# A change to a kernel

A Trainium2 kernel in raw Bass. Each change is traced through the code before it is run; then its result is given, and at the end why.

## The inputs

The reference program's inputs, by name, type and shape:

~~~text
x: float32 [32, 128, 128]
ctx_768: float32 [32, 128, 96]
L0_xattn_ln1_g: float32 [128]
L0_xattn_ln1_b: float32 [128]
L0_xattn_Wq1: float32 [128, 1024]
L0_xattn_Wk1: float32 [128, 1024]
L0_xattn_Wv1: float32 [128, 1024]
L0_xattn_Wo1: float32 [1024, 128]
L0_xattn_bo1: float32 [128]
L0_xattn_ln2_g: float32 [128]
L0_xattn_ln2_b: float32 [128]
L0_xattn_Wq2: float32 [128, 1024]
L0_xattn_Wk2: float32 [96, 1024]
L0_xattn_Wv2: float32 [96, 1024]
L0_xattn_Wo2: float32 [1024, 128]
L0_xattn_bo2: float32 [128]
L0_xattn_ln3_g: float32 [128]
L0_xattn_ln3_b: float32 [128]
L0_xattn_Wp: float32 [128, 1024]
L0_xattn_bp: float32 [1024]
L0_xattn_Wf2: float32 [512, 128]
L0_xattn_bf2: float32 [128]
L1_xattn_Wq: float32 [128, 128]
L1_xattn_bq: float32 [128]
L1_xattn_Wk: float32 [96, 128]
L1_xattn_bk: float32 [128]
L1_xattn_Wv: float32 [96, 128]
L1_xattn_bv: float32 [128]
L1_xattn_Wo: float32 [128, 128]
L1_xattn_bo: float32 [128]
L1_xattn_ln_g: float32 [128]
L1_xattn_ln_b: float32 [128]
L1_xattn_W1: float32 [128, 512]
L1_xattn_b1: float32 [512]
L1_xattn_W2: float32 [512, 128]
L1_xattn_b2: float32 [128]
L2_xattn_Wq: float32 [128, 1024]
L2_xattn_Wk: float32 [96, 1024]
L2_xattn_Wv: float32 [96, 1024]
L2_xattn_Wo: float32 [1024, 128]
L2_xattn_bo: float32 [128]
L2_xattn_gamma: float32 [128]
L2_xattn_beta: float32 [128]
L3_xattn_Wq: float32 [128, 128]
L3_xattn_Wk: float32 [128, 96]
L3_xattn_Wv: float32 [128, 96]
L3_xattn_Wo: float32 [128, 128]
L3_xattn_bo: float32 [128]
~~~

## The kernel

This version passes the check below. Parts that the changes do not touch are left out, as marked.

~~~python
from contextlib import ExitStack
from dataclasses import dataclass
import concourse.bass as bass
from concourse import mybir
FP32 = mybir.dt.float32
ALU = mybir.AluOpType
ACT = mybir.ActivationFunctionType
AX = mybir.AxisListType
BATCHES, TOKENS, DIM = 32, 128, 128
CTX = 96
HEADS = 16
WIDE = 64
# ... lines 13 to 15 left out
FF_HIDDEN = 4 * DIM
BANK = 512
START_COUNT = 10
SLOT_HEADS = 8
# ... lines 20 to 36 left out
class At:
    def __init__(self, n, i=None):
        self.n, self.i = n, i
    def plus(self, k):
        return At(self.n + k, self.i)
    def times(self, per, k=0):
        if self.i is None:
            return per * self.n + k
        return self.i * per + (per * self.n + k)
    @property
    def index(self):
# ... lines 48 to 54 stand in the diff
        self.per_step = dict.fromkeys(seen, 0)
        for _, _, engine in order:
            self.per_step[engine] += 1
# ... lines 58 to 64 stand in the diff
                    self.at_fill.append((engine, seen[engine]))
    def count(self, name, at):
        base = self.nth[name, at.n]
        return base if at.i is None else at.i * self.per_step[self.engine[name]] + base
    def bank(self, name, at):
        return self.fill[name, at.n] % self.BANKS
    def before(self, name, at):
        n = self.fill[name, at.n] - self.BANKS
        if n < 0:
            return None
        engine, base = self.at_fill[n]
        return engine, (base if at.i is None else at.i * self.per_step[engine] + base)
def pipeline(engine, step, first, last, steady_first, steady_last, before_loop=lambda: None):
    count = (steady_last - steady_first + 1) // 2 * 2
    for t in range(first, steady_first):
        step(At(t))
    before_loop()
    with engine.Fori(0, count // 2) as turn:
        i = turn * 2
        step(At(steady_first, i))
        step(At(steady_first + 1, i))
    for t in range(steady_first + count, last + 1):
        step(At(t))
# ... lines 88 to 90 left out
def build(nc, a, out):
    ctx = ExitStack()
    with ctx:
        def sb(name, shape):
            return ctx.enter_context(nc.sbuf_tensor(name, shape, FP32))
        def sem(name):
            return ctx.enter_context(nc.semaphore(name))
        x = sb("x", [TOKENS, BATCHES, DIM])
        ctxT = sb("ctxT", [CTX + 1, BATCHES, TOKENS])
        ident = sb("ident", [128, 128])
        ones_row = CTX
        W = {}
# ... lines 103 to 105 left out
        for layer in ("L1", "L3"):
# ... lines 107 to 111 left out
        head_mask = sb("head_mask", [128, SLOT_HEADS])
        quad_mask = sb("quad_mask", [128, 4])
        wp = sb("wp", [DIM, 2 * FF_HIDDEN])
        wf2 = sb("wf2", [128, 4, DIM])
        w1 = sb("w1", [DIM, FF_HIDDEN])
        w2 = sb("w2", [128, 4, DIM])
        bp = sb("bp", [128, 8])
        b1 = sb("b1", [128, 4])
        norm = {n: (sb(f"{n}_g", [DIM, 1]), sb(f"{n}_b", [DIM, 1])) for n in ("ln1", "ln2", "ln3", "L1_ln", "L2_ln")}
# ... lines 121 to 126 stand in the diff
                W[layer, w] = first_layers.enter_context(nc.sbuf_tensor(f"{layer}_w{w}", shape, FP32))
        consts_ready = sem("consts_ready")
# ... lines 129 to 132 left out
        loaded = {g: sem(f"loaded_{g}") for g in groups}
        stored = sem("stored")
        loads = dict.fromkeys(loaded, 0)
        def load(queue, group, dst, src):
            loads[group] += 16
            queue.dma_start(dst, src).then_inc(loaded[group], 16)
# ... lines 139 to 167 left out
        def later_loads(sp, t):
# ... lines 169 to 209 left out
        def set_ones_row(pool, part):
            batches = slice(early * part, early * (part + 1))
            nc.gpsimd.memset(ctxT[ones_row:ones_row + 1, batches, :], 1.0).then_inc(ones_row_ready, 1)
            pool.wait_ge(ones_row_ready, part + 1)
        def set_masks(pool):
            nc.gpsimd.memset(head_mask[:, :], 1.0).then_inc(mask_ready, 1)
            steps = 1
# ... lines 217 to 227 left out
            pool.wait_ge(mask_ready, steps + 1)
        ALL = 16
        with nc.sbuf_tensor("ctx_rows", [TOKENS, BATCHES, CTX], FP32) as ctx_rows:
            with nc.allow_non_contiguous_dma(reason="a few hundred bias elements, once"):
                first = Layer("L0a", W["L0a", "q"], W["L0a", "k"], W["L0a", "v"], W["L0a", "o"], bias["L0a"],
                              scale=WIDE ** -0.5, kv_rows=DIM, norm=norm["ln1"], from_context=False,
                              norm_loaded=((loaded["ln1"], ALL * 2),),
# ... lines 235 to 237 left out
                second = Layer("L0b", W["L0b", "q"], W["L0b", "k"], W["L0b", "v"], W["L0b", "o"], bias["L0b"],
                               scale=WIDE ** -0.5, kv_rows=CTX, norm=norm["ln2"], norm_loaded=loaded_L0b,
                               qk_loaded=(loaded_L0b, ()), rest_loaded=loaded_L0b)
                setup = Setup(ctx_rows, ((loaded["ctx"], ALL),),
                              [(W["L3", w], W["L3", w + "T"], cols)
                               for w, cols in (("q", DIM), ("k", CTX), ("v", CTX), ("o", DIM))],
# ... lines 244 to 259 stand in the diff
        narrow = Layer("L3", W["L3", "qT"], W["L3", "kT"], W["L3", "vT"], W["L3", "oT"], bias["L3"],
                       scale=NARROW ** -0.5, kv_rows=CTX)
# ... lines 262 to 267 stand in the diff
    weights: list
# ... lines 269 to 275 stand in the diff
    SQUARES = TOKENS // SQUARE
    LANDED = 16 * SQUARES
    items = BATCHES * len(layers)
    first, last = -7, items
# ... lines 280 to 283 left out
    weights_step = items - 2
    by_pe = ((items - 2, 1), (items - 1, 0), (items - 1, 1))
    other_orders = {t: order[:8] + [(f"ctx{n}", 0, "act") for n in groups] + order[8:] for t, groups in turns.items()}
# ... lines 287 to 299 stand in the diff
        return at.n % BATCHES == 0 and at.i is None
    def batch(at):
        return at.times(1, -BATCHES * (at.n // BATCHES))
    with ExitStack() as ctx:
        def sb(tile, shape):
            return ctx.enter_context(nc.sbuf_tensor(f"{name}_{tile}", shape, FP32))
        def sem(signal):
            return ctx.enter_context(nc.semaphore(f"{name}_{signal}"))
        rows_h = sb("rows_h", [TOKENS, DIM])
        hT = sb("hT", [DIM, 2, 2, TOKENS])
# ... lines 310 to 318 left out
        stats = sb("stats", [TOKENS, 2, 6])
        wait_carrier = sb("wait_carrier", [TOKENS, 1])
        table_loader = sb("table_loader", [TOKENS, 1])
        moments = sb("moments", [TOKENS, 2, 2])
        var_eps = sb("var_eps", [TOKENS, 2, 1])
        rstd = sb("rstd", [TOKENS, 2, 1])
# ... lines 325 to 331 left out
        emptied = {"act": sem("ring_emptied_act"), "dve": sem("ring_emptied_dve")}
        stats_ready, moments_ready = sem("stats_ready"), sem("moments_ready")
        var_ready, rstd_ready = sem("var_ready"), sem("rstd_ready")
# ... lines 335 to 353 left out
        def bank(fill, at):
            return ring_banks[:, ring.bank(fill, at), :]
        def await_filled(engine, fill, at):
            engine.wait_ge(filled[ring.engine[fill]], ring.count(fill, at))
        def await_emptied(engine, fill, at):
            engine.wait_ge(emptied[ring.engine[fill]], ring.count(fill, at))
        def await_all(engine, ready):
            for semaphore, value in ready:
                engine.wait_ge(semaphore, value)
        def steps(engine, step, before_loop=lambda n: None):
# ... lines 364 to 417 left out
        def _(pe):
            keep_clock(nc, scores[:, 0, 0, 0, :], ident, START_COUNT)
            def start_fill(fill, at):
                before = ring.before(fill, at)
                if before:
                    pe.wait_ge(emptied[before[0]], before[1])
                return bank(fill, at)
            def filled_by(instruction, fill):
                instruction.then_inc(filled[ring.engine[fill]], 1)
# ... lines 427 to 500 left out
                filled_by(nc.tensor.transpose(start_fill("hT", at)[:, 0:TOKENS], rows_h[:, :], ident[:, :]), "hT")
# ... lines 502 to 510 left out
            def turn_context(at, n):
                if n == 0:
                    await_all(pe, setup.ctx_loaded)
# ... lines 514 to 518 left out
            def turn_weights(at):
                await_all(pe, setup.weights_loaded)
# ... lines 521 to 524 left out
            def step(t):
                if here(t, 2):
                    score(t.plus(2), 0)
                    score(t.plus(2), 1)
# ... lines 529 to 535 stand in the diff
                if here(t, 4):
                    queries_keys(t.plus(4), 0)
                    queries_keys(t.plus(4), 1)
                if t.i is None:
# ... lines 540 to 619 left out
        def _(dve):
# ... lines 621 to 651 left out
            def add_up(at):
                dve.wait_ge(exp_ready[1], at.times(1, 1))
                nc.vector.tensor_reduce(sums[:, :, 1, :], slot_probs(at, 1).rearrange("p (r i) k -> p r i k", r=2),
                                        AX.X, ALU.add).then_inc(sum_ready, 1)
# ... lines 656 to 663 left out
            def turn_squares(at, s):
# ... lines 665 to 667 left out
                nc.vector.transpose(squares[:, at.n % 2, :, SLOT_HEADS * s:SLOT_HEADS * (s + 1), :]
                                    .rearrange("p j h a -> p h j a"),
                                    slot_probs(at, s).rearrange("p h (j b) -> p h j b", b=SQUARE)
# ... lines 671 to 680 stand in the diff
                dve.wait_ge(x_bias_ready, at.times(1, 1))
                nc.vector.tensor_tensor(x[:, batch(at), :], bank("Wo", at)[:, 0:DIM], x_bias[:, at.n % 2, :],
                                        ALU.add).then_inc(emptied["dve"], 1)
            def turned_weights(at):
# ... lines 685 to 687 left out
                done.then_inc(emptied["dve"], 1)
            def turned_probs(at, n):
                await_filled(dve, f"T{n}", at)
                nc.vector.tensor_copy(turned_to(at, n), by_head(bank(f"T{n}", at))).then_inc(emptied["dve"], 1)
            def step(t):
                if here(t, 2):
# ... lines 694 to 700 stand in the diff
                if here(t, -1):
                    finish(t.plus(-1))
                if t.n == items - 3 and t.i is None:
# ... lines 704 to 707 left out
                if t.n == items - 1:
                    turned_probs(t, 2)
                if here(t, 1) and (t.i is not None or (t.n + 1, 1) not in by_pe):
# ... lines 711 to 719 stand in the diff
                    invert(t.plus(2), 1)
                if here(t, 2) and (t.i is not None or (t.n + 2, 0) not in by_pe):
                    turn_squares(t.plus(2), 0)
            def before_loop(n):
                if n == 0:
                    dve.wait_ge(*x_loaded["rest"])
            steps(dve, step, before_loop)
        @block.gpsimd
        def _(pool):
            def inverse_deviation(at):
                p = at.n % 2
                pool.wait_ge(moments_ready, at.times(1, 1))
                if at.n >= 2:
                    pool.wait_ge(rows_h_ready, at.times(1, -1))
                nc.gpsimd.tensor_tensor(var_eps[:, p, :], moments[:, p, 1:2], eps[:, :], ALU.add).then_inc(var_ready, 1)
# ... lines 735 to 744 left out
            def stage_context(at):
# ... lines 746 to 750 left out
                nc.gpsimd.tensor_copy(cT[:, at.n // 2 % 2, at.n % 2, :], ctxT[0:CTX, batch(at), :]).then_inc(cT_ready, 1)
            def divide(at, s):
                pool.wait_ge(inverted[s], at.times(1, 1))
                to = slot_probs(at, s).rearrange("p (r i) k -> p r i k", r=2)
                nc.gpsimd.tensor_tensor(to, to, inv_sum[:, :, s, :].unsqueeze(3)
                                        .to_broadcast([TOKENS, 2, GROUP, TOKENS]), ALU.mult).then_inc(divided, 1)
            def step(t):
                if here(t, 5) and layer_of(t.plus(5)).from_context:
                    stage_context(t.plus(5))
                if here(t, 1):
# ... lines 761 to 767 stand in the diff
                if t.i is None and t.n - min(turns) in range(4):
                    pool.wait_ge(divided, t.plus(2).times(2, 2))
                    setup.set_ones_row(pool, t.n - min(turns))
                if t.n == max(turns):
                    setup.set_masks(pool)
            def before_loop(n):
# ... lines 774 to 785 stand in the diff
    def here(at, lag):
        return 0 <= at.n + lag < BATCHES
    with ExitStack() as ctx:
        def sb(name, shape):
            return ctx.enter_context(nc.sbuf_tensor(f"{N.name}_{name}", shape, FP32))
        def sem(name):
            return ctx.enter_context(nc.semaphore(f"{N.name}_{name}"))
        rows_h = sb("rows_h", [TOKENS, DIM])
        hT = sb("hT", [DIM, 2, TOKENS])
# ... lines 795 to 801 left out
        oT = sb("oT", [128, TOKENS])
# ... lines 803 to 808 stand in the diff
        ring_banks = ctx.enter_context(nc.psum_tensor(f"{N.name}_ring", [128, Ring.BANKS, BANK], FP32))
        filled = {"act": sem("ring_filled_act"), "dve": sem("ring_filled_dve")}
        emptied = {"act": sem("ring_emptied_act"), "dve": sem("ring_emptied_dve")}
# ... lines 812 to 817 left out
        exp_ready = [sem("exp_ready_0"), sem("exp_ready_1")]
# ... lines 819 to 824 stand in the diff
        def await_filled(engine, name, at):
            engine.wait_ge(filled[ring.engine[name]], ring.count(name, at))
        def await_emptied(engine, name, at):
            engine.wait_ge(emptied[ring.engine[name]], ring.count(name, at))
        def steps(engine, step):
# ... lines 830 to 833 left out
        def _(pe):
            keep_clock(nc, scores[:, 0, 0, 0, :], ident, START_COUNT)
            for semaphore, value in waits:
                pe.wait_ge(semaphore, value)
            def start_fill(name, at):
                before = ring.before(name, at)
                if before:
                    pe.wait_ge(emptied[before[0]], before[1])
                return bank(name, at)
            def filled_by(instruction, name):
                instruction.then_inc(filled[ring.engine[name]], 1)
# ... lines 845 to 878 left out
            def weigh(name, at):
# ... lines 880 to 894 left out
                filled_by(last, name)
# ... lines 896 to 901 stand in the diff
                                           start=True, stop=True), "Wo")
            def step(t):
# ... lines 904 to 916 left out
                if here(t, 1):
# ... lines 918 to 923 stand in the diff
            steps(pe, step)
        @block.scalar
        def _(act):
            nc.scalar.activation(table_loader[:, :], ident[:, 0:1], ACT.Exp)
            def copied(to, src):
                nc.scalar.activation(to, src, ACT.Copy).then_inc(emptied["act"], 1)
# ... lines 930 to 941 left out
            def projections(at):
# ... lines 943 to 946 left out
                src = bank("qk", at)
# ... lines 948 to 964 left out
        def _(dve):
# ... lines 966 to 981 left out
            def subtract_maxima(at):
                nc.vector.tensor_tensor(probs[:, at.n % 2, 1, :, :],
                                        scores[:, 1, :, :, :].rearrange("p r i k -> p (r i) k"),
                                        row_max[:, 1, :].unsqueeze(2).to_broadcast([TOKENS, SLOT_HEADS, TOKENS]),
                                        ALU.subtract).then_inc(shifted, 1)
            def values(at):
                await_filled(dve, "v", at)
                nc.vector.tensor_copy(v[:, at.n % 2, :, :].rearrange("p g (j k) -> p g j k", k=SKEW)[:, :, :, 0:NARROW],
                                      bank("v", at)[:, 0:DIM].rearrange("p (g j d) -> p g j d", j=4, d=NARROW)
                                      ).then_inc(emptied["dve"], 1)
            def divide(at):
                await_filled(dve, "sum", at)
                nc.vector.reciprocal(invT[:, :], bank("sum", at)[:, 0:TOKENS]).then_inc(emptied["dve"], 1)
                await_emptied(dve, "sum", at)
                await_filled(dve, "PV", at)
                nc.vector.tensor_tensor(oT[:, :], bank("PV", at)[:, 0:TOKENS], invT[:, :],
                                        ALU.mult).then_inc(emptied["dve"], 1)
# ... lines 999 to 1004 stand in the diff
                                        ALU.add).then_inc(emptied["dve"], 1)
            def step(t):
                if here(t, 1):
                    row_maxima(t.plus(1), 0)
# ... lines 1009 to 1020 stand in the diff
        @block.gpsimd
        def _(pool):
            for semaphore, value in waits:
                pool.wait_ge(semaphore, value)
            def copy_rows(at):
                if at.n >= 1:
                    await_filled(pool, "hT", at.plus(-1))
                nc.gpsimd.tensor_copy(rows_h[:, :], x[:, at.index, :]).then_inc(rows_h_ready, 1)
            def stage_context(at):
                if at.n >= 2:
                    await_filled(pool, "v", at.plus(-2))
                nc.gpsimd.tensor_copy(cT[0:N.kv_rows, at.n % 2, :],
                                      ctxT[0:N.kv_rows, at.index, :]).then_inc(cT_ready, 1)
            def set_keys_apart(at):
                p = at.n % 2
                await_emptied(pool, "qk", at)
                nc.gpsimd.tensor_tensor(k_apart[:, p, :, :],
# ... lines 1038 to 1043 stand in the diff
                if here(t, 3) and not here(t, 1):
                    stage_context(t.plus(3))
                if here(t, 2):
# ... lines 1047 to 1052 stand in the diff
             ("n.T0", -3, "act"), ("n.T1", -3, "act"), ("w.Wo", -1, "dve"), ("n.T2", -3, "act"), ("n.T3", -3, "act"),
             ("n.iT", -3, "act"), ("w.q1", 2, "act"), ("n.hT", -1, "act"), ("w.k1", 2, "act"), ("n.PV", -3, "dve"),
             ("n.qk", -1, "act"), ("w.hT", 3, "dve"), ("w.v0", 1, "act"), ("n.Wo", -3, "dve"), ("w.v1", 1, "act"),
             ("n.v", -2, "act")]
    first, last = -4, BATCHES + 3
# ... lines 1058 to 1073 left out
    ring = Ring(order, range(first, last + 1), BATCHES,
# ... lines 1075 to 1080 left out
    def here(at, lag):
        return 0 <= at.n + lag < BATCHES
    with ExitStack() as ctx:
        def sb(name, shape):
            return ctx.enter_context(nc.sbuf_tensor(f"{W.name}{N.name}_{name}", shape, FP32))
        def sem(name):
            return ctx.enter_context(nc.semaphore(f"{W.name}{N.name}_{name}"))
# ... lines 1088 to 1098 left out
        stats = sb("stats", [TOKENS, 2, 6])
        wait_carrier = sb("wait_carrier", [TOKENS, 1])
        table_loader = sb("table_loader", [TOKENS, 1])
        moments = sb("moments", [TOKENS, 2, 2])
        var_eps = sb("var_eps", [TOKENS, 2, 1])
        rstd = sb("rstd", [TOKENS, 2, 1])
# ... lines 1105 to 1128 left out
        emptied = {"act": sem("ring_emptied_act"), "dve": sem("ring_emptied_dve")}
        stats_ready, moments_ready = sem("stats_ready"), sem("moments_ready")
        var_ready, rstd_ready = sem("var_ready"), sem("rstd_ready")
# ... lines 1132 to 1155 left out
        def bank(name, at):
            return ring_banks[:, ring.bank(name, at), :]
        def await_filled(engine, name, at):
            engine.wait_ge(filled[ring.engine[name]], ring.count(name, at))
# ... lines 1160 to 1181 left out
            def start_fill(name, at):
                before = ring.before(name, at)
                if before:
                    pe.wait_ge(emptied[before[0]], before[1])
                return bank(name, at)
            def filled_by(instruction, name):
                instruction.then_inc(filled[ring.engine[name]], 1)
# ... lines 1189 to 1839 left out
        def _(sp):
# ... lines 1841 to 1856 left out
            for t in range(first, last + 2):
# ... lines 1858 to 1863 left out
                if here(At(t), 1) and t + 1 != LAST_WIDE:
# ... lines 1865 to 1879 stand in the diff
        def sem(name):
            return ctx.enter_context(nc.semaphore(f"{layer}_{name}"))
        stats = sb("stats", [TOKENS, 2, SIZE, 6])
        wait_carrier = sb("wait_carrier", [TOKENS, 1])
        table_loader = sb("table_loader", [TOKENS, 1])
        moments = sb("moments", [TOKENS, 2, SIZE, 2])
# ... lines 1886 to 1892 stand in the diff
        gate_banks = ctx.enter_context(nc.psum_tensor(f"{layer}_gate", [128, GATE_BANKS, BANK], FP32))
        if gated:
            value_banks = ctx.enter_context(nc.psum_tensor(f"{layer}_value", [128, CHUNKS, BANK], FP32))
        out_bank = ctx.enter_context(nc.psum_tensor(f"{layer}_out", [128, BANK], FP32))
        turn_bank = ctx.enter_context(nc.psum_tensor(f"{layer}_turn", [128, BANK], FP32))
        stats_ready = sem("stats_ready")
        moments_ready = sem("moments_ready")
        var_ready = sem("var_ready")
        rstd_ready = sem("rstd_ready")
        rows_ready = sem("rows_ready")
        turned = sem("turned")
        hT_ready = sem("hT_ready")
# ... lines 1905 to 1911 left out
            base_sum = sem("base_sum")
# ... lines 1913 to 1919 stand in the diff
            return value_banks[:, c, 0:SIZE * TOKENS]
        @block.tensor
        def _(pe):
            keep_clock(nc, gate_banks[:, 0, 0:128], ident, START_COUNT)
# ... lines 1924 to 1938 stand in the diff
                            pe.wait_ge(gelu_ready, at.times(CHUNKS, c - 1))
                    elif at.n > 0:
                        pe.wait_ge(hidden_ready, at.times(CHUNKS, c - 3))
                    gate_col = FF_HIDDEN + 128 * c if gated else 128 * c
                    nc.tensor.matmul(gate_bank(c), w_in[:, gate_col:gate_col + 128], hT[:, at.n % 2, :],
                                     start=True, stop=True).then_inc(gate_full, 1)
                    if gated:
                        if at.n > 0:
                            pe.wait_ge(hidden_ready, at.times(CHUNKS, c - 3))
                        nc.tensor.matmul(value_bank(c), w_in[:, 128 * c:128 * c + 128],
                                         hT[:, at.n % 2, :], start=True, stop=True).then_inc(value_full, 1)
            def contract(at):
# ... lines 1951 to 1953 left out
                for k in range(SIZE):
                    for c in range(CHUNKS):
                        last = nc.tensor.matmul(out_bank[:, 128 * k:128 * (k + 1)],
                                                hidden[:, at.n % 2, c, 128 * k:128 * (k + 1)], w_out[:, c, :],
# ... lines 1958 to 1968 stand in the diff
            steps(pe, step)
        @block.scalar
        def _(act):
            nc.scalar.activation(table_loader[:, :], eps[:, :], ACT.Gelu)
            for semaphore, value in waits:
                act.wait_ge(semaphore, value)
            def activate(at):
                for c in range(CHUNKS):
                    act.wait_ge(gate_full, at.times(CHUNKS, c + 1))
                    if gated:
                        if at.n > 0:
                            act.wait_ge(hidden_ready, at.times(CHUNKS, c - 3))
                        nc.scalar.activation(gelu[:, c, :], gate_bank(c), ACT.Gelu,
                                             bias=b_in[:, CHUNKS + c:CHUNKS + c + 1]).then_inc(gelu_ready, 1)
                    else:
                        if at.n >= 2:
                            act.wait_ge(out_full, at.times(1, -1))
                        nc.scalar.activation(hidden[:, at.n % 2, c, :], gate_bank(c), ACT.Gelu,
                                             bias=b_in[:, c:c + 1]).then_inc(hidden_ready, 1)
# ... lines 1988 to 1990 left out
            steps(act, step)
        @block.vector
        def _(dve):
            for semaphore, value in waits:
# ... lines 1995 to 2019 stand in the diff
            def gate(at):
                for c in range(CHUNKS):
                    dve.wait_ge(value_full, at.times(CHUNKS, c + 1))
                    dve.wait_ge(gelu_ready, at.times(CHUNKS, c + 1))
                    nc.vector.scalar_tensor_tensor(hidden[:, at.n % 2, c, :], value_bank(c),
                                                   b_in[:, c:c + 1], gelu[:, c, :], ALU.add,
                                                   ALU.mult).then_inc(hidden_ready, 1)
            def finish(at):
                dve.wait_ge(out_full, at.times(1, 1))
                dve.wait_ge(base_ready, at.times(SIZE, SIZE))
                nc.vector.tensor_tensor(x[:, bass.ds(at.times(SIZE), SIZE), :],
# ... lines 2031 to 2047 stand in the diff
            steps(dve, step)
        @block.gpsimd
        def _(pool):
# ... lines 2051 to 2063 stand in the diff
                if at.n >= 2:
                    pool.wait_ge(out_added, at.times(1, -1))
                for k in range(SIZE):
                    row = base[:, at.n % 2, k, :]
                    if add_src:
                        nc.gpsimd.tensor_tensor(row, x[:, at.times(SIZE, k), :], src[:, at.times(SIZE, k), :],
                                                ALU.add).then_inc(base_sum, 1)
                        pool.wait_ge(base_sum, at.times(SIZE, k + 1))
                        nc.gpsimd.tensor_tensor(row, row, bias_out[:, :], ALU.add).then_inc(base_ready, 1)
                    else:
# ... lines 2074 to 2080 stand in the diff
            steps(pool, step)
def kernel(**inputs):
# ... lines 2083 to 2097 left out
~~~

## The check

Each version is built for the chip and then run in the instruction-level simulator with its race detector on. The run must end, and the outputs must be finite and agree with the reference within bounds. A version can fail by a data race, a semaphore race, a deadlock, NaN or inf, wrong values, a read of memory that it has not written, or a refusal by the build. The simulator fills memory that was never written with NaN and refuses most reads of bytes that still belong to an earlier tile. The race detector takes semaphore waits and drains, with what follows from them, as order. Queue order serves between TensorE's matmuls and transposes, except in the row-tile case below; on another engine it does not order a compute instruction's write after an earlier compute instruction's read, whatever the distance. It also counts as data races, when nothing orders them, two engines on one PSUM bank and 32-partition quadrant, reads included; two matmuls from different row tiles of one tiling mode into one bank and quadrant; and two Pool instructions in which different Q7 cores both read or both write the same 16 partitions, the cores being counted from each operand's start partition. A wait on an engine's compute instruction covers its earlier compute instructions. Most reads of SBUF or PSUM bytes last written under another tensor's name are refused, padding included.

## Change 1, to the kernel above

~~~diff
--- before.py
+++ after.py
@@ -48,7 +48,7 @@
         return self.times(1)
 class Ring:
     BANKS = 4
-    def __init__(self, order, steps, batches, other_orders):
+    def __init__(self, order, steps, batches, other_orders, beyond={}):
         self.batches = batches
         self.nth, self.fill, self.at_fill = {}, {}, []
         seen = {"act": 0, "dve": 0}
@@ -58,7 +58,7 @@
         self.engine = {name: engine for fills in (order, *other_orders.values()) for name, _, engine in fills}
         for step in steps:
             for name, lag, engine in other_orders.get(step, order):
-                if 0 <= step + lag < batches:
+                if 0 <= step + lag < batches + beyond.get(name, 0):
                     seen[engine] += 1
                     self.nth[name, step + lag] = seen[engine]
                     self.fill[name, step + lag] = len(self.at_fill)
@@ -121,6 +121,7 @@
         bias = {n: sb(f"bias_{n}", [128, DIM]) for n in ("L0a", "L0b", "L0ff", "L1", "L1ff", "L2", "L3")}
         minus_half = sb("minus_half", [128, 1])
         eps = sb("eps", [128, 1])
+        ff_hT = sb("ff_hT", [DIM, Front.GROUPS, Front.SIZE * TOKENS])
         first_layers = ctx.enter_context(ExitStack())
         for layer in ("L0a", "L0b"):
             for w, shape in (("q", [DIM, INNER]), ("k", [DIM, INNER]), ("v", [DIM, INNER]), ("o", [128, INNER // 128, DIM])):
@@ -244,16 +245,18 @@
                               ((loaded["L3"], ALL * 5),), set_ones_row, set_masks)
                 wide_attention(nc, "L0", [first, second], x,
                                {0: (loaded["x_first"], ALL), 2: (loaded["x_early"], ALL), "rest": (loaded["x"], ALL)},
-                               ctxT, ident, minus_half, eps, setup, later_loads)
-                assert loads["L0b"] == ALL * 7
+                               ctxT, ident, minus_half, eps, setup, later_loads,
+                               Front(ff_hT, norm["ln3"], ((loaded["L0ff"], ALL * 6),)))
+                assert loads["L0b"] == ALL * 7 and loads["L0ff"] == ALL * 6
         first_layers.close()
-        feed_forward(nc, "L0ff", x, x, wp, wf2, bp, bias["L0ff"], norm["ln3"], ident, minus_half, eps, gated=True,
+        feed_forward(nc, "L0ff", x, x, wp, wf2, bp, bias["L0ff"], norm["ln3"], ident, minus_half, eps, ff_hT, gated=True,
                      waits=[(loaded["L0ff"], loads["L0ff"])])
         with nc.sbuf_tensor("y", [TOKENS, BATCHES, DIM], FP32) as y:
             text = Layer("L1", W["L1", "q"], W["L1", "k"], W["L1", "v"], W["L1", "o"], bias["L1"],
                          scale=NARROW ** -0.5, kv_rows=CTX + 1, q_bias=bq)
-            narrow_attention(nc, text, x, y, ctxT, ident, quad_mask, [(loaded["L1"], loads["L1"])])
-            feed_forward(nc, "L1ff", x, y, w1, w2, b1, bias["L1ff"], norm["L1_ln"], ident, minus_half, eps, gated=False,
+            narrow_attention(nc, text, x, y, ctxT, ident, quad_mask, minus_half, eps,
+                             [(loaded["L1"], loads["L1"])], Front(ff_hT, norm["L1_ln"], ()))
+            feed_forward(nc, "L1ff", x, y, w1, w2, b1, bias["L1ff"], norm["L1_ln"], ident, minus_half, eps, ff_hT, gated=False,
                          waits=[(loaded["L1"], loads["L1"])])
         wide = Layer("L2", W["L2", "q"], W["L2", "k"], W["L2", "v"], W["L2", "o"], bias["L2"], scale=1.0,
                      kv_rows=CTX, norm=norm["L2_ln"], out_scale=WIDE ** -0.5)
@@ -262,6 +265,15 @@
         wide_and_narrow(nc, wide, narrow, x, ctxT, ident, minus_half, eps, quad_mask,
                         [(loaded["L2"], loads["L2"]), (loaded["L3"], loads["L3"])], (out_dram, stored))
 @dataclass
+class Front:
+    GROUPS = 2
+    SIZE = 2
+    hT: object
+    norm: tuple
+    norm_loaded: tuple
+    def of(self, n):
+        return self.hT[:, n // self.SIZE, TOKENS * (n % self.SIZE):TOKENS * (n % self.SIZE + 1)]
+@dataclass
 class Setup:
     ctx_rows: object
     ctx_loaded: tuple
@@ -269,7 +281,8 @@
     weights_loaded: tuple
     set_ones_row: object
     set_masks: object
-def wide_attention(nc, name, layers, x, x_loaded, ctxT, ident, minus_half, eps, setup, sync_program):
+def wide_attention(nc, name, layers, x, x_loaded, ctxT, ident, minus_half, eps, setup, sync_program,
+                   front):
     order = [("v0", 1, "act"), ("v1", 1, "act"), ("hT", 5, "dve"), ("Wo", -1, "dve"), ("qa", 4, "act"),
              ("ka", 4, "act"), ("qb", 4, "act"), ("kb", 4, "act"), ("PV0", 0, "act"), ("PV1", 0, "act")]
     SQUARE = 32
@@ -287,13 +300,16 @@
     other_orders[items - 3] = order[:9] + [("T2", 1, "dve"), ("T3", 1, "act")] + order[9:]
     other_orders[items - 2] = order + [("T0", 1, "act"), ("T1", 1, "dve"), ("weights", 0, "dve")]
     other_orders[items - 1] = order[:9] + [("T2", 0, "dve"), ("T3", 0, "act")] + order[9:]
-    ring = Ring(order, range(first, last + 1), items, other_orders)
+    front_items = front.GROUPS * front.SIZE
+    ring = Ring(order, range(first, last + 1), items, other_orders, {"hT": front_items})
     chunks = INNER // 128
     half_rows = 64
     GROUP = 4
     PAIR = 2 * TOKENS
     def here(at, lag):
         return 0 <= at.n + lag < items
+    def here_h(at, lag):
+        return 0 <= at.n + lag < items + front_items
     def layer_of(at):
         return layers[at.n // BATCHES]
     def starts_layer(at):
@@ -529,7 +545,7 @@
                 if here(t, 1):
                     values(t.plus(1), 0)
                     values(t.plus(1), 1)
-                if here(t, 5):
+                if here_h(t, 5):
                     transpose_h(t.plus(5))
                 if here(t, -1):
                     project_out(t.plus(-1))
@@ -671,10 +687,12 @@
                                     ).then_inc(squares_turned, 1)
             def turned_h(at):
                 await_filled(dve, "hT", at)
-                norm = layer_of(at).norm
+                last_stage = at.n >= items
+                norm = front.norm if last_stage else layer_of(at).norm
                 if starts_layer(at):
-                    await_all(dve, layer_of(at).norm_loaded)
-                nc.vector.tensor_scalar(hT[:, at.n // 2 % 2, at.n % 2, :], bank("hT", at)[:, 0:TOKENS],
+                    await_all(dve, front.norm_loaded if last_stage else layer_of(at).norm_loaded)
+                to = front.of(at.n - items) if last_stage else hT[:, at.n // 2 % 2, at.n % 2, :]
+                nc.vector.tensor_scalar(to, bank("hT", at)[:, 0:TOKENS],
                                         norm[0][:, :], norm[1][:, :], ALU.mult, ALU.add).then_inc(emptied["dve"], 1)
             def finish(at):
                 await_filled(dve, "Wo", at)
@@ -694,7 +712,7 @@
                     row_maxima(t.plus(2), 0)
                     negate_maxima(t.plus(2))
                     row_maxima(t.plus(2), 1)
-                if here(t, 5):
+                if here_h(t, 5):
                     turned_h(t.plus(5))
                 if here(t, 2):
                     subtract_maxima(t.plus(2))
@@ -711,9 +729,9 @@
                     turn_squares(t.plus(1), 1)
                 if here(t, 2):
                     invert(t.plus(2), 0)
-                if here(t, 6):
+                if here_h(t, 6):
                     normalise(t.plus(6))
-                if here(t, 7):
+                if here_h(t, 7):
                     statistics(t.plus(7))
                 if here(t, 2):
                     add_up(t.plus(2))
@@ -761,7 +779,7 @@
                     add_bias(t.plus(1))
                 if here(t, 2):
                     divide(t.plus(2), 0)
-                if here(t, 7):
+                if here_h(t, 7):
                     inverse_deviation(t.plus(7))
                 if here(t, 2):
                     divide(t.plus(2), 1)
@@ -774,12 +792,15 @@
                 if n == 1:
                     await_emptied(pool, "ctx7", At(max(turns)))
             steps(pool, step, before_loop)
-def narrow_attention(nc, N, x, dst, ctxT, ident, head_mask, waits):
+def narrow_attention(nc, N, x, dst, ctxT, ident, head_mask, minus_half, eps, waits, front):
     order = [("T0", 0, "act"), ("T1", 0, "act"), ("Wo", -1, "dve"), ("T2", 0, "act"), ("T3", 0, "act"),
              ("qk", 2, "act"), ("v", 1, "dve"), ("hT", 3, "dve"), ("sum", 0, "dve"), ("PV", 0, "dve")]
     first, last = -3, BATCHES
     steady_first, steady_last = 3, BATCHES - 4
-    ring = Ring(order, range(first, last + 1), BATCHES, {})
+    front_first = BATCHES - 2
+    front_steps = range(front_first, front_first + front.GROUPS)
+    ring = Ring(order, range(first, last + 1), BATCHES,
+                {t: order[:8] + [(f"front{t - front_first}", 0, "dve")] + order[8:] for t in front_steps})
     GROUP = 4
     QUAD = DIM // 4
     SKEW = QUAD + NARROW
@@ -803,6 +824,12 @@
         probs = sb("probs", [TOKENS, 2, 2, SLOT_HEADS, TOKENS])
         probsT = sb("probsT", [TOKENS, HEADS, TOKENS])
         table_loader = sb("table_loader", [TOKENS, 1])
+        stats = sb("stats", [TOKENS, front.SIZE, 6])
+        wait_carrier = sb("wait_carrier", [TOKENS, 1])
+        moments = sb("moments", [TOKENS, front.SIZE, 2])
+        var_eps = sb("var_eps", [TOKENS, front.SIZE])
+        rstd = sb("rstd", [TOKENS, front.SIZE])
+        front_rows = sb("front_rows", [TOKENS, front.SIZE, DIM])
         row_max = sb("row_max", [TOKENS, 2, SLOT_HEADS])
         neg_max = sb("neg_max", [TOKENS, SLOT_HEADS])
         scores = ctx.enter_context(nc.psum_tensor(f"{N.name}_scores", [TOKENS, 2, 2, GROUP, TOKENS], FP32))
@@ -819,6 +846,11 @@
         keys_apart = sem("keys_apart")
         cleared = sem("cleared")
         ones_ready = sem("ones_ready")
+        stats_ready = sem("stats_ready")
+        moments_ready = sem("moments_ready")
+        var_ready = sem("var_ready")
+        rstd_ready = sem("rstd_ready")
+        front_rows_ready = sem("front_rows_ready")
         block = ctx.enter_context(nc.Block())
         def bank(name, at):
             return ring_banks[:, ring.bank(name, at), :]
@@ -896,6 +928,12 @@
             def transpose_h(at):
                 pe.wait_ge(rows_h_ready, at.times(1, 1))
                 filled_by(nc.tensor.transpose(start_fill("hT", at)[:, 0:TOKENS], rows_h[:, :], ident[:, :]), "hT")
+            def transpose_front(at, g):
+                pe.wait_ge(front_rows_ready, front.SIZE * (g + 1))
+                to = start_fill(f"front{g}", at)
+                for k in range(front.SIZE):
+                    last = nc.tensor.transpose(to[:, TOKENS * k:TOKENS * (k + 1)], front_rows[:, k, :], ident[:, :])
+                filled_by(last, f"front{g}")
             def project_out(at):
                 await_emptied(pe, "PV", at)
                 filled_by(nc.tensor.matmul(start_fill("Wo", at)[:, 0:DIM], oT[:, :], N.wo[:, :],
@@ -918,6 +956,8 @@
                     values(t.plus(1))
                 if here(t, 3):
                     transpose_h(t.plus(3))
+                if t.i is None and t.n in front_steps:
+                    transpose_front(t, t.n - front_first)
                 if here(t, 0):
                     weigh("sum", t)
                     weigh("PV", t)
@@ -999,6 +1039,30 @@
             def turned_h(at):
                 await_filled(dve, "hT", at)
                 nc.vector.tensor_copy(hT[:, at.n % 2, :], bank("hT", at)[:, 0:TOKENS]).then_inc(emptied["dve"], 1)
+            def front_statistics(g):
+                for k in range(front.SIZE):
+                    if k == 0 and g >= 1:
+                        dve.wait_ge(front_rows_ready, front.SIZE * g)
+                    nc.vector.bn_stats(stats[:, k, :], dst[:, front.SIZE * g + k, :]).then_inc(stats_ready, 1)
+                for k in range(front.SIZE):
+                    if k == 0:
+                        dve.wait_ge(stats_ready, front.SIZE * (g + 1))
+                        nc.vector.memset(wait_carrier[:, :], 0.0)
+                    nc.vector.bn_aggr(moments[:, k, :], stats[:, k, :]).then_inc(moments_ready, 1)
+            def front_normalise(at, g):
+                dve.wait_ge(moments_ready, front.SIZE * (g + 1))
+                dve.wait_ge(rstd_ready, g + 1)
+                if g >= 1:
+                    await_filled(dve, f"front{g - 1}", at.plus(-1))
+                for k in range(front.SIZE):
+                    nc.vector.tensor_scalar(front_rows[:, k, :], dst[:, front.SIZE * g + k, :],
+                                            moments[:, k, 0:1], rstd[:, k:k + 1],
+                                            ALU.subtract, ALU.mult).then_inc(front_rows_ready, 1)
+            def front_turned(at, g):
+                await_filled(dve, f"front{g}", at)
+                nc.vector.tensor_scalar(front.hT[:, g, :], bank(f"front{g}", at)[:, 0:front.SIZE * TOKENS],
+                                        front.norm[0][:, :], front.norm[1][:, :],
+                                        ALU.mult, ALU.add).then_inc(emptied["dve"], 1)
             def finish(at):
                 await_filled(dve, "Wo", at)
                 nc.vector.tensor_tensor(dst[:, at.index, :], bank("Wo", at)[:, 0:DIM], N.bias[:, :],
@@ -1009,12 +1073,18 @@
                     negate_maxima(t.plus(1))
                 if here(t, -1):
                     finish(t.plus(-1))
+                if t.i is None and t.n in front_steps:
+                    front_normalise(t, t.n - front_first)
                 if here(t, 1):
                     row_maxima(t.plus(1), 1)
                     subtract_maxima(t.plus(1))
                     values(t.plus(1))
                 if here(t, 3):
                     turned_h(t.plus(3))
+                if t.i is None and t.n in front_steps:
+                    front_turned(t, t.n - front_first)
+                if t.i is None and t.n + 1 in front_steps:
+                    front_statistics(t.n + 1 - front_first)
                 if here(t, 0):
                     divide(t)
             steps(dve, step)
@@ -1038,6 +1108,16 @@
                                         kT[:, p, :].unsqueeze(1).to_broadcast([128, GROUP, TOKENS]),
                                         head_mask[:, :].unsqueeze(2).to_broadcast([128, GROUP, TOKENS]),
                                         ALU.mult).then_inc(keys_apart, 1)
+            def front_inverse_deviation(g):
+                pool.wait_ge(moments_ready, front.SIZE * (g + 1))
+                if g >= 1:
+                    pool.wait_ge(front_rows_ready, front.SIZE * g)
+                nc.gpsimd.tensor_tensor(var_eps[:, :], moments[:, :, 1],
+                                        eps[:, :].to_broadcast([TOKENS, front.SIZE]), ALU.add).then_inc(var_ready, 1)
+                pool.wait_ge(var_ready, g + 1)
+                nc.gpsimd.tensor_tensor(rstd[:, :], var_eps[:, :],
+                                        minus_half[:, :].to_broadcast([TOKENS, front.SIZE]),
+                                        ALU.pow).then_inc(rstd_ready, 1)
             def step(t):
                 if here(t, 3):
                     copy_rows(t.plus(3))
@@ -1047,6 +1127,8 @@
                     set_keys_apart(t.plus(2))
                 if here(t, 3) and here(t, 1):
                     stage_context(t.plus(3))
+                if t.i is None and t.n + 1 in front_steps:
+                    front_inverse_deviation(t.n + 1 - front_first)
             steps(pool, step)
 def wide_and_narrow(nc, W, N, x, ctxT, ident, minus_half, eps, head_mask, waits, store):
     order = [("w.PV0", -1, "act"), ("w.PV1", -1, "act"), ("w.q0", 2, "act"), ("w.k0", 2, "act"),
@@ -1865,15 +1947,17 @@
                     away(At(t + 1), 0)
                     back(At(t + 1), 0)
             sp.wait_ge(stored, 16 * BATCHES)
-def feed_forward(nc, layer, x, src, w_in, w_out, b_in, bias_out, norm, ident, minus_half, eps, *, gated, waits):
+def feed_forward(nc, layer, x, src, w_in, w_out, b_in, bias_out, norm, ident, minus_half, eps, hT, *, gated, waits):
     SIZE = 2
     GROUPS = BATCHES // SIZE
     CHUNKS = FF_HIDDEN // 128
     GATE_BANKS = 2 if gated else CHUNKS
     add_src = src is not x
-    stats_first = (-2, -1) if gated else (-2,)
+    READY = Front.GROUPS
     def here(at, lag):
         return 0 <= at.n + lag < GROUPS
+    def here_h(at, lag):
+        return READY <= at.n + lag < GROUPS
     with ExitStack() as ctx:
         def sb(name, shape):
             return ctx.enter_context(nc.sbuf_tensor(f"{layer}_{name}", shape, FP32))
@@ -1886,7 +1970,6 @@
         var_eps = sb("var_eps", [TOKENS, 2, SIZE])
         rstd = sb("rstd", [TOKENS, 2, SIZE])
         rows_h = sb("rows_h", [TOKENS, SIZE, DIM])
-        hT = sb("hT", [DIM, 2, SIZE * TOKENS])
         gelu = sb("gelu", [128, CHUNKS, SIZE * TOKENS]) if gated else None
         hidden = sb("hidden", [128, 2, CHUNKS, SIZE * TOKENS])
         base = sb("base", [TOKENS, 2, SIZE, DIM])
@@ -1913,7 +1996,7 @@
         base_ready = sem("base_ready")
         block = ctx.enter_context(nc.Block())
         def steps(engine, step):
-            pipeline(engine, step, -3, GROUPS - 1, 1 if gated else 2, GROUPS - 4)
+            pipeline(engine, step, -1, GROUPS - 1, 1 if gated else 2, GROUPS - 4)
         def gate_bank(c):
             return gate_banks[:, c % GATE_BANKS, 0:SIZE * TOKENS]
         def value_bank(c):
@@ -1924,15 +2007,16 @@
             for semaphore, value in waits:
                 pe.wait_ge(semaphore, value)
             def transpose_rows(at):
-                pe.wait_ge(rows_ready, at.times(SIZE, SIZE))
-                if at.n >= 1:
-                    pe.wait_ge(hT_ready, at.times(1, 0))
+                pe.wait_ge(rows_ready, at.times(SIZE, SIZE - SIZE * READY))
+                if at.n > READY:
+                    pe.wait_ge(hT_ready, at.times(1, -READY))
                 for k in range(SIZE):
                     last = nc.tensor.transpose(turn_bank[:, 128 * k:128 * (k + 1)], rows_h[:, k, :],
                                                ident[:, :])
                 last.then_inc(turned, 1)
             def expand(at):
-                pe.wait_ge(hT_ready, at.times(1, 1))
+                if at.n >= READY:
+                    pe.wait_ge(hT_ready, at.times(1, 1 - READY))
                 for c in range(CHUNKS):
                     if gated:
                         if at.n > 0 or c >= 2:
@@ -1958,11 +2042,9 @@
                                                 start=c == 0, stop=c == CHUNKS - 1)
                 last.then_inc(out_full, 1)
             def step(t):
-                if t.n == -1:
-                    transpose_rows(t.plus(2))
                 if here(t, 1):
                     expand(t.plus(1))
-                if here(t, 2) and t.n != -1:
+                if here_h(t, 2):
                     transpose_rows(t.plus(2))
                 if here(t, 0):
                     contract(t)
@@ -1995,25 +2077,25 @@
                 dve.wait_ge(semaphore, value)
             def statistics(at):
                 for k in range(SIZE):
-                    if k == 0 and at.n >= 2:
-                        dve.wait_ge(rstd_ready, at.times(1, -1))
+                    if k == 0 and at.n >= READY + 2:
+                        dve.wait_ge(rstd_ready, at.times(1, -1 - READY))
                     nc.vector.bn_stats(stats[:, at.n % 2, k, :], src[:, at.times(SIZE, k), :]).then_inc(stats_ready, 1)
                 for k in range(SIZE):
                     if k == 0:
-                        dve.wait_ge(stats_ready, at.times(SIZE, SIZE))
+                        dve.wait_ge(stats_ready, at.times(SIZE, SIZE - SIZE * READY))
                         nc.vector.memset(wait_carrier[:, :], 0.0)
                     nc.vector.bn_aggr(moments[:, at.n % 2, k, :], stats[:, at.n % 2, k, :]).then_inc(moments_ready, 1)
             def normalise(at):
-                dve.wait_ge(moments_ready, at.times(SIZE, SIZE))
-                dve.wait_ge(rstd_ready, at.times(1, 1))
-                if at.n >= 1:
-                    dve.wait_ge(turned, at.times(1, 0))
+                dve.wait_ge(moments_ready, at.times(SIZE, SIZE - SIZE * READY))
+                dve.wait_ge(rstd_ready, at.times(1, 1 - READY))
+                if at.n > READY:
+                    dve.wait_ge(turned, at.times(1, -READY))
                 for k in range(SIZE):
                     nc.vector.tensor_scalar(rows_h[:, k, :], src[:, at.times(SIZE, k), :],
                                             moments[:, at.n % 2, k, 0:1], rstd[:, at.n % 2, k:k + 1],
                                             ALU.subtract, ALU.mult).then_inc(rows_ready, 1)
             def scale_turned(at):
-                dve.wait_ge(turned, at.times(1, 1))
+                dve.wait_ge(turned, at.times(1, 1 - READY))
                 nc.vector.tensor_scalar(hT[:, at.n % 2, :], turn_bank[:, 0:SIZE * TOKENS],
                                         norm[0][:, :], norm[1][:, :],
                                         ALU.mult, ALU.add).then_inc(hT_ready, 1)
@@ -2031,17 +2113,15 @@
                                         out_bank[:, 0:SIZE * DIM].rearrange("p (k d) -> p k d", k=SIZE),
                                         base[:, at.n % 2, :, :], ALU.add).then_inc(out_added, 1)
             def step(t):
-                if t.n in stats_first:
+                if t.n == -1:
                     statistics(t.plus(3))
-                if here(t, 2):
+                if here_h(t, 2):
                     normalise(t.plus(2))
-                if t.n == -1:
-                    scale_turned(t.plus(2))
                 if gated and here(t, 1):
                     gate(t.plus(1))
-                if here(t, 2) and t.n != -1:
+                if here_h(t, 2):
                     scale_turned(t.plus(2))
-                if here(t, 3) and t.n not in stats_first:
+                if here_h(t, 3) and t.n != -1:
                     statistics(t.plus(3))
                 if here(t, 0):
                     finish(t)
@@ -2051,13 +2131,13 @@
             for semaphore, value in waits:
                 pool.wait_ge(semaphore, value)
             def inverse_deviation(at):
-                pool.wait_ge(moments_ready, at.times(SIZE, SIZE))
+                pool.wait_ge(moments_ready, at.times(SIZE, SIZE - SIZE * READY))
                 p = at.n % 2
-                if at.n >= 2:
-                    pool.wait_ge(rows_ready, at.times(SIZE, -SIZE))
+                if at.n >= READY + 2:
+                    pool.wait_ge(rows_ready, at.times(SIZE, -SIZE - SIZE * READY))
                 nc.gpsimd.tensor_tensor(var_eps[:, p, :], moments[:, p, :, 1],
                                         eps[:, :].to_broadcast([TOKENS, SIZE]), ALU.add).then_inc(var_ready, 1)
-                pool.wait_ge(var_ready, at.times(1, 1))
+                pool.wait_ge(var_ready, at.times(1, 1 - READY))
                 nc.gpsimd.tensor_tensor(rstd[:, p, :], var_eps[:, p, :], minus_half[:, :].to_broadcast([TOKENS, SIZE]),
                                         ALU.pow).then_inc(rstd_ready, 1)
             def residual(at):
@@ -2074,7 +2154,7 @@
                         nc.gpsimd.tensor_tensor(row, x[:, at.times(SIZE, k), :], bias_out[:, :],
                                                 ALU.add).then_inc(base_ready, 1)
             def step(t):
-                if here(t, 3):
+                if here_h(t, 3):
                     inverse_deviation(t.plus(3))
                 if here(t, 1):
                     residual(t.plus(1))
~~~

### Trace

1. Hunks in order.
 - `Ring`: `beyond` widens a name's range.
 - `build`: new `ff_hT` [128, 2, 256], 2048 B per partition; a `Front` goes to wide and narrow attention; an assert that L0ff is 96.
 - `Front`, `of(n)`.
 - `wide_attention`: `front_items` = 4, `here_h` for statistics, `inverse_deviation`, normalise, `transpose_h`, `turned_h`; items 64..67 go to `ff_hT`.
 - `narrow_attention`: fills `front0`, `front1` at steps 30, 31; six small SBUF tensors, five semaphores; statistics, rstd, rows, transposes and scaling for y batches 0..3.
 - `feed_forward`: own `hT` removed, all its front-end counts shifted by `READY` = 2, first step -1 instead of -3.

2. Wide ring. items is 64, so hT fills run to item 67, with lag 5 at step 62; `last` is 64, so the step exists. Every special order keeps `order[:8]` or `order[:9]`, hence hT third, after v0, v1 and before Wo. PE code has values, `transpose_h`, `project_out`: the same order. Step 62 fills v0, v1 (63), hT67, Wo61, PV0, PV1, T0, T1, weights. hT67 waits for four fills back: v1, v0, PV1(61), T3(62), so T3, an act fill of step 61. T0(63) has Wo61 and hT67 behind PV1 and PV0, so it needs hT67, emptied by DVE early in step 62. DVE takes `turned_h` before `finish`, as the fill order has hT before Wo. No cycle appears. The steady per-step counts come from `order` alone, which is unchanged.

3. Does `layer_of(At(64))` index past two layers? In `turned_h`, `front.norm if last_stage else layer_of(at).norm` evaluates the left arm, and the `await_all` argument is guarded likewise. `starts_layer(At(64))` is true only with `at.i` None; item 64 is turned at step 59, in the tail where i is None if the loops end before it. The loops' bounds are left out; they had to stop while t+7 was below 64, or the old unconditional loop body would have run past the items. `batch(At(64))` is 0, so items 64..67 read x batches 0..3. The bodies of statistics and normalise are left out.

4. Are those x batches final? `finish` of items 32..35 runs at steps 33..36; `statistics` of 64 runs at step 57. Both are on DVE, and DVE's later waits meet PE fills that PE made after `start_fill` waits for `emptied["dve"]` past those writes. That orders the read after the write. `inverse_deviation(67)` runs at Pool step 60 and waits for moments that DVE makes at step 60; normalise(67) follows at step 61, the transpose at 62.

5. The gain and bias: `front.norm_loaded` waits for loaded L0ff at 96, the full total by the new assert, so no partial DMA count can satisfy it. `feed_forward` L0ff itself uses ln3 behind only that semaphore, so ln3 is in the group. The issue points in `later_loads` are left out; whether they depend on late progress cannot be read. `ff_hT` writes: n-64 = 0..3 gives `[:, 0, 0:128]`, `[:, 0, 128:256]`, `[:, 1, ...]`: both groups whole, under the one name.

6. Narrow ring. Prologue -3..2, loop 3..28 (26 steps), tail 29..32, so steps 29..31 have i None. Step 30 fills: T0, T1, Wo29, T2, T3, v31, front0, sum30, PV30 (qk and hT are out of range). front0's predecessor four back is Wo29, emptied by `finish(29)` at DVE step 30 before `front_normalise`. Step 31: T0 waits for v31, T1 for front0, Wo30 for sum30, T2 for PV30, T3 for T0, front1 for T1, sum31 for Wo30, PV31 for T2. DVE in step 30 does finish, normalise, values, `front_turned`, statistics, divide, matching dve fill order Wo, v, front0, sum, PV. PE has `transpose_front` after `transpose_h` and before `weigh("sum", t)`. Each awaited release is issued without needing the waiting fill.

7. Narrow semaphores. Step 29: `front_statistics(0)` takes stats_ready and moments_ready to 2; Pool at the end of step 29 raises var_ready and rstd_ready to 1. Step 30: normalise waits for 2 and 1, gives front_rows_ready 2; PE waits for 2. Then `front_statistics(1)` waits front_rows_ready 2 before rewriting stats and moments. Could Pool still be reading moments? Normalise(0) had waited for rstd_ready 1, which follows Pool's add through var_ready. Could bn_stats overtake bn_aggr(0)'s read? Normalise had waited for moments_ready 2. Both close through front_rows_ready 2.

8. Pool group 1 waits moments_ready 4 and front_rows_ready 2: rstd's reader is done, and so is the earlier pow that read var_eps, since normalise waited for rstd_ready 1. The raw pair add → pow has `pool.wait_ge(var_ready, g + 1)`. Normalise(1) at step 31 waits 4, 2 and front0 filled at step 30, `at.plus(-1)`; that covers both transposes, because the `filled_by` increment is on the last one. The `wait_carrier` memset of group 1 comes after the wait for stats_ready 4, whose producers are later than the first memset.

9. Operands: front bank columns 0..255 of 512 fp32, one bank, written by full-array transposes; DVE reads one PSUM tensor with [128,1] scalars; Pool touches SBUF only. All start at partition 0. The Trainium skill's PSUM page lets TensorE write there and VectorE read, and wants different engines kept off the same bank and quadrant; filled and emptied waits do that. y batches 0..3 are written by loop-time `finish`, and each `divide` awaits emptied sum, which covers them. eps and minus_half come from an earlier phase.

10. feed_forward, gated: steps -1, 0, loop 1..12, tail 13..15. t=-1: statistics(2) waits own stats_ready 4-2 = 2; Pool makes rstd 1. t=0: normalise(2) waits moments 2, rstd 1; transpose waits rows 2; scale waits turned 1. Group 3 waits moments 4, rstd 2, turned 1; its transpose needs hT_ready 1. expand(2) waits hT_ready 1. Statistics(4) waits rstd 1, Pool(4) waits rows 2·4-6 = 2. Group 15: moments 28, rstd 14, turned 13; totals 28 and 14. Middle trip i=4 with At(1): group 7 normalise waits moments 12, rstd 6, turned 5: right.

11. Does scale_turned(2) overwrite `hT[:, 0]` while expand(0) reads it? PE issues expand(0), expand(1), then transpose(2); `dve.wait_ge(turned, ...)` is on that transpose and covers the earlier matmuls. Is step 0 cyclic? PE expand(1) needs hidden_ready of gate(0), done at DVE step -1; normalise(2) and gate(1) precede `scale_turned(2)`, and contract(0) follows the transpose that normalise allows. No cycle. Ungated: loop 2..11, tail 12..15; expand in the loop starts at group 3, so its `at.n >= READY` holds. Groups 0 and 1 need no wait inside the block, as their data came from the preceding phase under `ff_hT`. The block-end ordering is the same kind that x crosses.

12. Space: the feed-forward moves 2 KiB, the other phases grow by 2 to 3.2 KiB; the totals cannot be formed. Signatures match: `hT` stands before `*`, and both narrow and wide calls pass front last.

13. Weighing: no fault was found. The riskiest new access is the rewrite of the single-buffered stats and moments in `front_statistics(1)`; `dve.wait_ge(front_rows_ready, front.SIZE * g)` closes it. The remaining doubt is in left-out load timing, statistics bodies and space. The forecast is a pass.

Verdict before the run: it passes the check (chance of passing: 84 in 100).

### Result

The version passed the check.

## Why change 1 passed

A near version deadlocked:

~~~text
DeadlockException: Deadlock detected!
simulate(): machine quiescent with 17 timeline(s) still parked — deadlock:
  core 0 I-7213: parked on SemWait { wait: SyncWait { sync_type: semaphore, id: 181, ant_name: Some("L1_front_rows_ready"), wait_mode: sem_ge_imm, wait_value: Some(2), wait_reg: None }, receive_overhead_ns: 12 }
  core 0 I-7586: parked on SemWait { wait: SyncWait { sync_type: semaphore, id: 171, ant_name: Some("L1_shifted"), wait_mode: sem_ge_imm, wait_value: Some(31), wait_reg: None }, receive_overhead_ns: 8 }
[cut]
~~~

From that version to this one:

~~~diff
--- before.py
+++ after.py
@@ -798,5 +798,5 @@
     first, last = -3, BATCHES
     steady_first, steady_last = 3, BATCHES - 4
-    front_first = BATCHES - 3
+    front_first = BATCHES - 2
     front_steps = range(front_first, front_first + front.GROUPS)
     ring = Ring(order, range(first, last + 1), BATCHES,
~~~

The likeliest break was the guard `t.i is None`. Inside `engine.Fori`, `step` is traced with `At(3, i)` and `At(4, i)`, so a front action meant for a loop step is never emitted.

In `narrow_attention` the loop covers steps 3..28 and the tail 29..32. With `front_first = BATCHES - 2` the front steps are 30 and 31. The statistics and inverse deviation of group 0, guarded by `t.n + 1 in front_steps`, fall on step 29, the first tail step. They are issued, so `front_normalise` at step 30 gets `moments_ready` 2 and `rstd_ready` 1.

In the near version the front steps were 29 and 30, so group 0's statistics belonged to step 28, inside the loop, and were never issued. At step 29 DVE parks in `front_normalise(t, 0)` on `moments_ready`, ahead of `subtract_maxima(t.plus(1))` for item 30. The message fits: `L1_shifted` 31 is that item's increment. `L1_front_rows_ready` 2 is likely the wait in `transpose_front` for group 0; the message does not name the engine. Waits for increments that no emitted instruction supplies, or only ones held behind a parked wait, decide the case, a rule seen in the code and the message.

The trace in hindsight. The forecast was right. Steps 6 and 7 decided it: the tail is 29..32, and group 0's statistics and `rstd` fall on step 29.

Step 9 is false in "y batches 0..3 are written by loop-time `finish`". `finish` has lag -1, so batches 0 and 1 are written at prologue steps 1 and 2, and batches 2 and 3 at loop steps 3 and 4. All precede step 29, so the finding stands.

Steps 3, 4 and 5 leaned on left-out lines: the wide loop bounds, the statistics body and the issue points in `later_loads`. Step 12 could not total the space. The pass settles these for the build and simulator; a chip run is not run.

To carry over. When work guarded by `t.i is None` is added around a traced loop, check that its earliest stage, here one step before `front_first`, lands on an unrolled step and not only the stage that consumes it.
